# A change to a kernel

A Trainium2 kernel in Tile for eight cores. Each change is traced through the code before it is run; then its result is given, and at the end why.

## The inputs

From the reference program:

~~~python
kernel_name = 'mk_perceiver_d1_seqx_r2_3732ef'
~~~

The reference program's inputs, by name, type and shape, before any split over the cores:

~~~text
x: bfloat16 [64, 32, 512]
ctx_512: bfloat16 [64, 257, 256]
L0_xattn_Wq: bfloat16 [512, 512]
L0_xattn_Wkv: bfloat16 [1024, 256]
L0_xattn_Wo: bfloat16 [512, 512]
L0_attn_wq: bfloat16 [512, 512]
L0_attn_w_down: bfloat16 [512, 256]
L0_attn_wk_up: bfloat16 [256, 512]
L0_attn_wv_up: bfloat16 [256, 512]
L0_attn_wo: bfloat16 [512, 512]
L0_ffn_Wr: bfloat16 [512, 8]
L0_ffn_W1: bfloat16 [8, 512, 768]
L0_ffn_W2: bfloat16 [8, 768, 512]
L0_ffn_W3: bfloat16 [8, 512, 768]
~~~

## The kernel

This version passes the check below.

~~~python
import math
from contextlib import ExitStack
import ml_dtypes
import numpy as np
from concourse import mybir
from concourse.kernels.custom_comms.mesh import tile_mesh_allgather_device
BF = mybir.dt.bfloat16
F32 = mybir.dt.float32
ALU = mybir.AluOpType
ACT = mybir.ActivationFunctionType
AX = mybir.AxisListType
ALL = ("core_a", "core_b", "hbm")
NB, NQ, D, C, S, H, HD = 8, 32, 512, 256, 257, 16, 32
E, HID, CAP = 8, 768, 112
REST = 256 - CAP
NPRE = 3
NMID = 3
EPS = 1e-5
def input_shard_spec():
    return {"x": (ALL, None, None), "ctx_512": (ALL, None, None)}
def _consts():
    p = np.arange(128)
    ident = np.eye(128)
    tri = (p[:, None] <= p[None, :]).astype(np.float32)
    ones = np.ones((128, 128))
    iota = np.broadcast_to(1 + np.arange(256)[None, :], (128, 256))
    cb = np.concatenate([ident, tri, ones, iota], axis=1).astype(ml_dtypes.bfloat16)
    inv = (1.0 / 10000.0 ** (np.arange(0, HD, 2, dtype=np.float32) / HD)).astype(np.float32)
    ang = np.outer(np.arange(NQ, dtype=np.float32), inv)
    cos, sin = np.cos(ang), np.sin(ang)
    d = p % HD
    ct = cos[:, d // 2].T
    st = sin[:, d // 2].T * np.where(d % 2 == 0, -1.0, 1.0)[:, None]
    sc = 1.0 / math.sqrt(HD)
    bm = np.zeros((128, 4))
    bm[:4, :4] = np.eye(4)
    cf = np.concatenate([ct * sc, st * sc, ct, st, bm, np.full((128, 1), -0.5)], axis=1).astype(np.float32)
    return cb, cf
def kernel(tc, ins, outs):
    nc = tc.nc
    pe, act, dve, pool = nc.tensor, nc.scalar, nc.vector, nc.gpsimd
    out = outs[0]
    cb_np, cf_np = _consts()
    cb_d = nc.inline_tensor(cb_np, name="constb")
    cf_d = nc.inline_tensor(cf_np, name="constf")
    x_d = ins["x"].rearrange("b q d -> (b q) d").rearrange("(t p) d -> p t d", p=128)
    ctx_f = ins["ctx_512"].rearrange("b s c -> (b s) c")
    with ExitStack() as st:
        cst = st.enter_context(tc.sbuf_pool(name="cst", bufs=1))
        wp = st.enter_context(tc.sbuf_pool(name="wp", bufs=NPRE))
        stb = st.enter_context(ExitStack())
        bt = stb.enter_context(tc.sbuf_pool(name="bt", bufs=1))
        wk = stb.enter_context(tc.sbuf_pool(name="wk", bufs=2))
        sta = st.enter_context(ExitStack())
        at = sta.enter_context(tc.sbuf_pool(name="at", bufs=1, side="right"))
        wka = sta.enter_context(tc.sbuf_pool(name="wka", bufs=3, side="right"))
        wpt = sta.enter_context(tc.sbuf_pool(name="wpt", bufs=4, side="right"))
        psx = st.enter_context(tc.psum_pool(name="psx", bufs=1))
        ps = st.enter_context(tc.psum_pool(name="ps", bufs=2))
        ps2 = st.enter_context(tc.psum_pool(name="ps2", bufs=2))
        def bank(dt=F32):
            return ps.tile([128, 512 if dt == F32 else 1024], dt, name="bank", tag="bank")
        def bank2():
            return ps2.tile([128, 2, 512], F32, name="bank2", tag="bank2")
        X = [psx.tile([128, D], F32, name=f"X{t}") for t in range(2)]
        x_sb = cst.tile([128, 2, D], BF, name="x_sb")
        nc.sync.dma_start(out=x_sb[:], in_=x_d)
        cb = cst.tile([128, 640], BF, name="cb")
        nc.scalar.dma_start(out=cb[:], in_=cb_d[:, :])
        cf = cst.tile([128, 133], F32, name="cf")
        nc.scalar.dma_start(out=cf[:], in_=cf_d[:, :])
        WqT = at.tile([128, 4, D], BF, name="WqT")
        nc.sync.dma_start_transpose(out=WqT[:], in_=ins["L0_xattn_Wq"][:, :])
        Wk = at.tile([128, 4, C], BF, name="Wk")
        nc.scalar.dma_start(
            out=Wk[:], in_=ins["L0_xattn_Wkv"][0:D, :].rearrange("(g p) c -> p g c", p=128)
        )
        ctxT = at.tile([128, 2, 2064], BF, name="ctxT")
        WvT = at.tile([128, 2, D], BF, name="WvT")
        for k in range(2):
            nc.sync.dma_start_transpose(
                out=ctxT[:, :, k * 1024 : (k + 1) * 1024], in_=ctx_f[k * 1024 : (k + 1) * 1024, :]
            )
            if k == 0:
                nc.sync.dma_start_transpose(out=WvT[:], in_=ins["L0_xattn_Wkv"][D : 2 * D, :])
        ctxE = at.tile([8, C], BF, name="ctxE")
        nc.sync.dma_start(out=ctxE[:], in_=ctx_f[2048:2056, :])
        WoT = bt.tile([128, 4, D], BF, name="WoT")
        nc.sync.dma_start_transpose(out=WoT[:], in_=ins["L0_xattn_Wo"][:, :])
        def wload(nm, rows, cols):
            t = bt.tile([128, rows // 128, cols], BF, name="w_" + nm)
            nc.sync.dma_start(out=t[:], in_=ins[nm].rearrange("(k p) n -> p k n", p=128))
            return t
        wq = wload("L0_attn_wq", D, D)
        wku = wload("L0_attn_wk_up", C, D)
        wd = wload("L0_attn_w_down", D, C)
        wvu = wload("L0_attn_wv_up", C, D)
        wo = wload("L0_attn_wo", D, D)
        Wr = wload("L0_ffn_Wr", D, E)
        def wexp(e, wp):
            w1 = wp.tile([128, 4, HID], BF, name="w1")
            nc.sync.dma_start(out=w1[:], in_=ins["L0_ffn_W1"][e].rearrange("(k p) n -> p k n", p=128))
            w3 = wp.tile([128, 4, HID], BF, name="w3")
            nc.sync.dma_start(out=w3[:], in_=ins["L0_ffn_W3"][e].rearrange("(k p) n -> p k n", p=128))
            w2 = wp.tile([128, 6, D], BF, name="w2")
            nc.sync.dma_start(out=w2[:], in_=ins["L0_ffn_W2"][e].rearrange("(k p) n -> p k n", p=128))
            return w1, w3, w2
        wexps = {}
        for e in range(NPRE):
            wexps[e] = wexp(e, wp)
        ident = cb[:, 0:128]
        tri = cb[:, 128:256]
        ones = cb[:, 256:384]
        iota = cb[:, 384:640]
        cq, sq = cf[:, 0:32], cf[:, 32:64]
        csk = cf[:, 64:128].rearrange("p (a q) -> p a q", a=2)
        bmask = cf[0:4, 128:132]
        mhalf = cst.tile([128, 1], F32, name="mhalf")
        st.enter_context(
            tc.manual_schedule(
                engines={
                    mybir.EngineType.PE, mybir.EngineType.Activation,
                    mybir.EngineType.DVE, mybir.EngineType.Pool,
                }
            )
        )
        warm = at.tile([128, 512], BF, name="warm")
        dve.memset(warm[:], 0.0)
        pool.memset(mhalf[:], -0.5)
        wact = cst.tile([1, 8], BF, name="wact")
        def warmup(n):
            for _ in range(n):
                pw_ = bank()
                pe.matmul(pw_[:], lhsT=warm[:, 0:128], rhs=warm[:], start=True, stop=True)
        act.activation(out=wact[:], in_=warm[0:1, 0:8], func=ACT.Exp)
        warmup(13)
        def ln_stats(src, k):
            stt = k.tile([128, 6], F32, name="ln_st")
            dve.bn_stats(out=stt[:], in_=src)
            mv = k.tile([128, 2], F32, name="ln_mv")
            dve.bn_aggr(out=mv[:], in_=stt[:])
            rs = k.tile([128, 1], F32, name="ln_rs")
            ve = k.tile([128, 1], F32, name="ln_ve")
            dve.tensor_scalar(out=ve[:], in0=mv[:, 1:2], scalar1=EPS, scalar2=None, op0=ALU.add)
            pool.tensor_tensor(out=rs[:], in0=ve[:], in1=mhalf[:], op=ALU.pow)
            return mv, rs
        def ln_apply(src, dst, mv, rs):
            dve.tensor_scalar(
                out=dst, in0=src, scalar1=mv[:, 0:1], scalar2=rs[:], op0=ALU.subtract, op1=ALU.mult
            )
        def transpose4(src):
            pt = bank(BF)
            for c in range(4):
                pe.transpose(pt[:, c * 128 : (c + 1) * 128], src[:, c * 128 : (c + 1) * 128], ident)
            return pt
        ctxL = ctxT[:, :, 0:2056].rearrange("p c (b s) -> p c b s", b=NB)
        Vl = at.tile([128, 2, D], BF, name="Vl")
        PLm = at.tile([128, H, 4, NQ], BF, name="PLm")
        QtT = at.tile([128, 2, 2, 16, 4, NQ], BF, name="QtT")
        OT = at.tile([128, 4, 256], BF, name="OT")
        Vx = at.tile([128, NB, 2, D], BF, name="Vx")
        PLt = [at.tile([128, 4, 4], BF, name=f"PL{t}") for t in range(2)]
        Ps, sms, dgs, PTs = {}, {}, {}, {}
        xnT, QT = {}, {}
        def q_ln(t):
            mv, rs = ln_stats(x_sb[:, t, :], wka)
            xn = wka.tile([128, D], BF, name="xnq", bufs=2)
            ln_apply(x_sb[:, t, :], xn[:], mv, rs)
            pt = transpose4(xn)
            xnT[t] = wka.tile([128, 4, 128], BF, name="xnT", bufs=2)
            act.copy(out=xnT[t][:], in_=pt[:, 0:512].rearrange("p (c t) -> p c t", c=4))
        def q_proj(t):
            pq = bank()
            for g in range(4):
                for k in range(4):
                    pe.matmul(
                        pq[:, g * 128 : (g + 1) * 128], lhsT=WqT[:, k, g * 128 : (g + 1) * 128],
                        rhs=xnT[t][:, k, :], start=(k == 0), stop=(k == 3),
                    )
            QT[t] = wka.tile([128, 4, 128], BF, name="QT", bufs=2)
            p4 = pq[:].rearrange("p (g t) -> p g t", g=4)
            act.activation(out=QT[t][:], in_=p4, func=ACT.Copy, scale=1.0 / math.sqrt(HD))
        def q_fold(t, gp):
            tiles = [bank2(), bank2()]
            for gg in range(2):
                g = 2 * gp + gg
                for cc in range(2):
                    for i in range(4):
                        pe.matmul(
                            tiles[i // 2][:, i % 2, (2 * cc + gg) * 128 : (2 * cc + gg + 1) * 128],
                            lhsT=Wk[32 * i : 32 * i + 32, g, cc * 128 : (cc + 1) * 128],
                            rhs=QT[t][32 * i : 32 * i + 32, g, :],
                            start=True, stop=True, tile_position=(32 * i, 0),
                        )
            for i in range(4):
                o = QtT[:, t, :, 8 * gp : 8 * gp + 8, i, :]
                src = tiles[i // 2][:, i % 2, :].rearrange("p (c n q) -> p c n q", c=2, q=NQ)
                if i % 2 == 0:
                    dve.tensor_copy(out=o, in_=src)
                else:
                    act.copy(out=o, in_=src)
                if i == 1:
                    yield
            yield
        wqs = bt.tile([128, 4, D], BF, name="wqs")
        wkus = bt.tile([128, 2, D], BF, name="wkus")
        def swap_weights():
            for dst, src, nk in ((wqs, wq, 4), (wkus, wku, 2)):
                s4 = src[:].rearrange("p k (n two) -> p k n two", two=2)
                d4 = dst[:].rearrange("p k (n two) -> p k n two", two=2)
                for k in range(nk):
                    for a in range(2):
                        pool.tensor_copy(out=d4[:, k, :, a], in_=s4[:, k, :, 1 - a])
                    yield
        def last_keys():
            pt = bank(BF)
            for cc in range(2):
                pe.transpose(pt[:, cc * 8 : cc * 8 + 8], ctxE[:, cc * 128 : (cc + 1) * 128], cb[0:8, 0:8])
            dve.tensor_copy(
                out=ctxT[:, :, 2048:2056], in_=pt[:, 0:16].rearrange("p (c k) -> p c k", c=2)
            )
        def last_vals(t):
            pv = bank()
            for cc in range(2):
                pe.matmul(
                    pv[0:4, :], lhsT=ctxL[:, cc, 4 * t : 4 * t + 4, 256], rhs=WvT[:, cc, :],
                    start=(cc == 0), stop=(cc == 1),
                )
            act.copy(out=Vl[0:4, t, :], in_=pv[0:4, :])
        scs = {}
        def a_sc(b, gp):
            if gp == 0:
                Ps[b] = wka.tile([128, 4, S], BF, name="P")
                sms[b] = wka.tile([128, 8], F32, name="sm")
            sc = bank2()
            scs[b, gp] = sc
            for gg in range(2):
                g = 2 * gp + gg
                for cc in range(2):
                    pe.matmul(
                        sc[:, gg, 0:S], lhsT=QtT[:, b // 4, cc, 4 * g + b % 4, :, :],
                        rhs=ctxT[:, cc, b * S : (b + 1) * S], start=(cc == 0), stop=(cc == 1),
                    )
        def a_exp(b, gp):
            sc, sm = scs.pop((b, gp)), sms[b]
            dve.tensor_reduce(
                out=sm[:, 4 + 2 * gp : 6 + 2 * gp], in_=sc[:, :, 0:S], axis=AX.X, op=ALU.max, negate=True
            )
            for gg in range(2):
                g = 2 * gp + gg
                act.activation(
                    out=Ps[b][:, g, :], in_=sc[:, gg, 0:S], func=ACT.Exp,
                    bias=sm[:, 4 + g : 5 + g], accum_out=sm[:, g : g + 1],
                )
        def a_norm(b):
            rs = wka.tile([128, 4], F32, name="rs")
            dve.reciprocal(out=rs[:], in_=sms[b][:, 0:4])
            pool.tensor_tensor(out=PLt[b // 4][:, :, b % 4], in0=Ps[b][:, :, 256], in1=rs[:], op=ALU.mult)
            dg = wka.tile([128, 4, 128], BF, name="dg", bufs=2)
            pool.tensor_tensor(
                out=dg[:], in0=ident.unsqueeze(1).to_broadcast([128, 4, 128]),
                in1=rs[:].unsqueeze(2).to_broadcast([128, 4, 128]), op=ALU.mult,
            )
            dgs[b] = dg
        def a_trans(b):
            PTs[b] = wpt.tile([128, 2, 512], BF, name="PT")
            for kc in range(2):
                pp = bank()
                for g in range(4):
                    pe.matmul(
                        pp[:, g * 128 : (g + 1) * 128],
                        lhsT=Ps[b][:, g, kc * 128 : (kc + 1) * 128], rhs=dgs[b][:, g, :],
                        start=True, stop=True,
                    )
                if kc == 0:
                    dve.tensor_copy(out=PTs[b][:, kc, :], in_=pp[:])
                else:
                    act.copy(out=PTs[b][:, kc, :], in_=pp[:])
        def a_vproj(b):
            for kc in range(2):
                pv = bank()
                for cc in range(2):
                    pe.matmul(
                        pv[:], lhsT=ctxT[:, cc, b * S + kc * 128 : b * S + (kc + 1) * 128], rhs=WvT[:, cc, :],
                        start=(cc == 0), stop=(cc == 1),
                    )
                if kc == 0:
                    dve.tensor_copy(out=Vx[:, b, kc, :], in_=pv[:])
                else:
                    act.copy(out=Vx[:, b, kc, :], in_=pv[:])
        def a_last(t):
            pl = bank2()
            for a in range(2):
                for g in range(4):
                    pe.matmul(
                        pl[0:4, a, g * 128 : (g + 1) * 128], lhsT=PLt[t][:, g, :], rhs=ident, start=True, stop=True
                    )
            for bb in range(4):
                src = pl[0:4, bb % 2, :].rearrange("p (h q) -> p h q", h=H)
                o, m = PLm[0:4, :, bb, :], bmask[:, bb : bb + 1]
                if bb % 2 == 0:
                    dve.tensor_scalar(out=o, in0=src, scalar1=m, scalar2=None, op0=ALU.mult)
                else:
                    act.activation(out=o, in_=src, func=ACT.Copy, scale=m)
        def a_pv(t):
            po = bank()
            for g in range(4):
                for i in range(4):
                    h = 4 * g + i
                    pe.matmul(
                        po[32 * i : 32 * i + 32, g * 128 : (g + 1) * 128],
                        lhsT=Vl[:, t, 32 * h : 32 * h + 32], rhs=PLm[:, h, :, :],
                        start=True, stop=False, tile_position=(0, 32 * i),
                    )
                for bb in range(4):
                    b = 4 * t + bb
                    for kc in range(2):
                        for i in range(4):
                            h = 4 * g + i
                            pe.matmul(
                                po[32 * i : 32 * i + 32, g * 128 + bb * 32 : g * 128 + bb * 32 + 32],
                                lhsT=Vx[:, b, kc, 32 * h : 32 * h + 32],
                                rhs=PTs[b][:, kc, 32 * h : 32 * h + 32],
                                start=False, stop=(bb == 3 and kc == 1), tile_position=(0, 32 * i),
                            )
            act.copy(out=OT[:, :, t * 128 : (t + 1) * 128], in_=po[:].rearrange("p (g n) -> p g n", g=4))
        def a_out(t):
            pe.matmul(X[t][:], lhsT=ident, rhs=x_sb[:, t, :], start=True, stop=False)
            for g in range(4):
                pe.matmul(
                    X[t][:], lhsT=OT[:, g, t * 128 : (t + 1) * 128], rhs=WoT[:, g, :],
                    start=False, stop=(g == 3),
                )
        identf = cst.tile([128, 128], F32, name="identf")
        dve.tensor_copy(out=identf[:], in_=ident)
        def residual(t, keep):
            pe.matmul(X[t][:], lhsT=identf[:], rhs=keep[:], start=True, stop=False)
        def proj(p, w, rhs, nk, cols):
            for g in range(cols // 128):
                for k in range(nk):
                    pe.matmul(
                        p[:, g * 128 : (g + 1) * 128],
                        lhsT=w[:, k, g * 128 : (g + 1) * 128], rhs=rhs[:, k, :],
                        start=(k == 0), stop=(k == nk - 1),
                    )
        def sattn_half(t):
            mv, rs = ln_stats(X[t][:], wk)
            x1 = wk.tile([128, D], F32, name="x1")
            act.copy(out=x1[:], in_=X[t][:])
            yield
            xn = wk.tile([128, D], BF, name="xn")
            ln_apply(x1[:], xn[:], mv, rs)
            yield
            pt = transpose4(xn)
            yield
            xT = wk.tile([128, 4, 128], BF, name="xT")
            act.copy(out=xT[:], in_=pt[:, 0:512].rearrange("p (c t) -> p c t", c=4))
            yield
            pl = bank()
            proj(pl, wd, xT, 4, 256)
            pq = bank2()
            proj(pq[:, 0, :], wq, xT, 4, 512)
            yield
            lat = wk.tile([128, 2, 128], BF, name="lat")
            act.copy(out=lat[:], in_=pl[:, 0:256].rearrange("p (c t) -> p c t", c=2))
            qa = wk.tile([128, 2, 512], BF, name="qa")
            dve.tensor_tensor(
                out=qa[:, 0, :].rearrange("p (g q) -> p g q", q=32),
                in0=pq[:, 0, :].rearrange("p (g q) -> p g q", q=32),
                in1=cq.unsqueeze(1).to_broadcast([128, 16, 32]), op=ALU.mult,
            )
            proj(pq[:, 1, :], wqs, xT, 4, 512)
            yield
            qs_ = wk.tile([128, 512], BF, name="qs_")
            act.copy(out=qs_[:], in_=pq[:, 1, :])
            pool.tensor_tensor(
                out=qa[:, 1, :].rearrange("p (g q) -> p g q", q=32), in0=qs_[:].rearrange("p (g q) -> p g q", q=32),
                in1=sq.unsqueeze(1).to_broadcast([128, 16, 32]), op=ALU.mult,
            )
            pk = bank2()
            proj(pk[:, 0, :], wku, lat, 2, 512)
            proj(pk[:, 1, :], wkus, lat, 2, 512)
            yield
            ka = wk.tile([128, 2, 512], BF, name="ka")
            dve.tensor_tensor(
                out=ka[:].rearrange("p a (g q) -> p a g q", q=32),
                in0=pk[:].rearrange("p a (g q) -> p a g q", q=32),
                in1=csk.unsqueeze(2).to_broadcast([128, 2, 16, 32]), op=ALU.mult,
            )
            pv = bank()
            for k in range(2):
                pe.matmul(pv[:], lhsT=lat[:, k, :], rhs=wvu[:, k, :], start=(k == 0), stop=(k == 1))
            yield
            kT = wk.tile([128, 4, 128], BF, name="kT")
            dve.tensor_tensor(
                out=kT[:].rearrange("p g q -> p (g q)"), in0=ka[:, 0, :], in1=ka[:, 1, :], op=ALU.add
            )
            qT = wk.tile([128, 4, 128], BF, name="qT")
            dve.tensor_tensor(
                out=qT[:].rearrange("p g q -> p (g q)"), in0=qa[:, 0, :], in1=qa[:, 1, :], op=ALU.add
            )
            V = wk.tile([128, D], BF, name="V")
            act.copy(out=V[:], in_=pv[:])
            yield
            scp = [bank2(), bank2()]
            for ip in range(2):
                for g in range(4):
                    for j in range(4):
                        for ii in range(2):
                            i = 2 * ip + ii
                            pe.matmul(
                                scp[ip][32 * j : 32 * j + 32, ii, g * 32 : (g + 1) * 32],
                                lhsT=qT[32 * i : 32 * i + 32, g, 32 * j : 32 * j + 32],
                                rhs=kT[32 * i : 32 * i + 32, g, 32 * j : 32 * j + 32],
                                start=True, stop=True, tile_position=(32 * i, 32 * j),
                            )
            yield
            s4 = [scp[ip][:, :, 0:128].rearrange("p i (g k) -> p i g k", g=4) for ip in range(2)]
            shp = [128, 2, 4, 32]
            two = range(2)
            nm = [wk.tile([128, 2, 4], F32, name="nm2") for _ in two]
            sb = [wk.tile(shp, F32, name="sb") for _ in two]
            ex = [wk.tile(shp, F32, name="ex") for _ in two]
            sm = [wk.tile([128, 2, 4], F32, name="sm2") for _ in two]
            rs = [wk.tile([128, 2, 4], F32, name="rs2") for _ in two]
            Pn = [wk.tile(shp, BF, name="Pn") for _ in two]
            PT = wk.tile([128, 4, 4, 32], BF, name="PT2")
            for i in two:
                dve.tensor_reduce(out=nm[i][:], in_=s4[i], axis=AX.X, op=ALU.max)
            yield
            for i in two:
                dve.tensor_tensor(out=sb[i][:], in0=s4[i], in1=nm[i][:].unsqueeze(3).to_broadcast(shp), op=ALU.subtract)
                act.activation(out=ex[i][:], in_=sb[i][:], func=ACT.Exp)
            yield
            residual(t, x1)
            for i in two:
                dve.tensor_reduce(out=sm[i][:], in_=ex[i][:], axis=AX.X, op=ALU.add)
            yield
            for i in two:
                dve.reciprocal(out=rs[i][:], in_=sm[i][:])
            for i in two:
                dve.tensor_tensor(out=Pn[i][:], in0=ex[i][:], in1=rs[i][:].unsqueeze(3).to_broadcast(shp), op=ALU.mult)
            yield
            for i in two:
                dve.transpose(
                    out=PT[:, 2 * i : 2 * i + 2, :, :].rearrange("p i g k -> p (i g k)"),
                    in_=Pn[i][:].rearrange("p i g k -> p (i g k)"),
                )
            yield
            O2 = wk.tile([128, 4, 4, 32], BF, name="O2")
            pos_ = [bank2(), bank2()]
            for jp in range(2):
                for g in range(4):
                    for i in range(4):
                        for jj in range(2):
                            j = 2 * jp + jj
                            h = 4 * g + i
                            pe.matmul(
                                pos_[jp][32 * i : 32 * i + 32, jj, g * 32 : (g + 1) * 32],
                                lhsT=V[32 * j : 32 * j + 32, 32 * h : 32 * h + 32],
                                rhs=PT[32 * j : 32 * j + 32, i, g, :],
                                start=True, stop=True, tile_position=(32 * j, 32 * i),
                            )
            yield
            for jp in range(2):
                o = O2[:, :, 2 * jp : 2 * jp + 2, :].rearrange("p g j q -> p j g q")
                src = pos_[jp][:, :, 0:128].rearrange("p j (g q) -> p j g q", g=4)
                if jp == 0:
                    act.copy(out=o, in_=src)
                else:
                    dve.tensor_copy(out=o, in_=src)
            yield
            for g in range(4):
                pe.matmul(X[t][:], lhsT=O2[:, g, :, :], rhs=wo[:, g, :], start=False, stop=(g == 3))
            yield
        xn3 = cst.tile([128, 2, D], BF, name="xn3")
        x2 = [wk.tile([128, D], F32, name="x2") for _ in range(2)]
        mask = cst.tile([128, 2, E], BF, name="mask")
        comb = cst.tile([128, 2, E], BF, name="comb")
        posm = cst.tile([128, 2, E], F32, name="posm")
        onehot = cst.tile([128, 2, E, CAP], BF, name="onehot")
        flag = cst.tile([1, 1], mybir.dt.int32, name="flag")
        def route_half(t):
            mv, rs = ln_stats(X[t][:], wk)
            act.copy(out=x2[t][:], in_=X[t][:])
            yield
            ln_apply(x2[t][:], xn3[:, t, :], mv, rs)
            yield
            pt = transpose4(xn3[:, t, :])
            yield
            xT = wk.tile([128, 4, 128], BF, name="xT")
            act.copy(out=xT[:], in_=pt[:, 0:512].rearrange("p (c t) -> p c t", c=4))
            yield
            pl = bank()
            for k in range(4):
                pe.matmul(pl[:, 0:E], lhsT=xT[:, k, :], rhs=Wr[:, k, :], start=(k == 0), stop=(k == 3))
            yield
            m8 = wk.tile([128, 8], F32, name="m8")
            dve.max(out=m8[:], in_=pl[:, 0:E])
            dve.tensor_scalar(out=mask[:, t, :], in0=pl[:, 0:E], scalar1=m8[:, 1:2], scalar2=None, op0=ALU.is_ge)
            d = wk.tile([128, E], F32, name="ld")
            dve.tensor_scalar(out=d[:], in0=pl[:, 0:E], scalar1=m8[:, 0:1], scalar2=None, op0=ALU.subtract)
            ex = wk.tile([128, E], F32, name="lex")
            act.activation(out=ex[:], in_=d[:], func=ACT.Exp)
            yield
            pp = bank()
            if t == 0:
                pe.matmul(pp[:, 0:E], lhsT=tri, rhs=mask[:, 0, :], start=True, stop=True)
            else:
                pe.matmul(pp[:, 0:E], lhsT=ones, rhs=mask[:, 0, :], start=True, stop=False)
                pe.matmul(pp[:, 0:E], lhsT=tri, rhs=mask[:, 1, :], start=False, stop=True)
            residual(t, x2[t])
            yield
            dve.tensor_tensor(out=posm[:, t, :], in0=pp[:, 0:E], in1=mask[:, t, :], op=ALU.mult)
            for e in range(E):
                dve.tensor_scalar(
                    out=onehot[:, t, e, :], in0=iota[:, 0:CAP], scalar1=posm[:, t, e : e + 1], scalar2=None,
                    op0=ALU.is_equal,
                )
                if e == 3:
                    yield
            w = wk.tile([128, E], F32, name="lw")
            den = wk.tile([128, 1], F32, name="lden")
            dve.tensor_tensor(out=w[:], in0=ex[:], in1=mask[:, t, :], op=ALU.mult)
            dve.tensor_reduce(out=den[:], in_=w[:], axis=AX.X, op=ALU.add)
            rd = wk.tile([128, 1], F32, name="lrd")
            dve.reciprocal(out=rd[:], in_=den[:])
            dve.tensor_scalar(out=comb[:, t, :], in0=w[:], scalar1=rd[:], scalar2=None, op0=ALU.mult)
        def overflow_flag():
            pc = bank()
            for t in range(2):
                pe.matmul(pc[:, 0:E], lhsT=ones, rhs=mask[:, t, :], start=(t == 0), stop=(t == 1))
            mc = cst.tile([128, 1], F32, name="mc")
            dve.tensor_reduce(out=mc[:], in_=pc[:, 0:E], axis=AX.X, op=ALU.max)
            dve.tensor_scalar(out=flag[:], in0=mc[0:1, :], scalar1=float(CAP), scalar2=None, op0=ALU.is_gt)
        def chain(*gens):
            for g_ in gens:
                yield from g_
        q_ln(0)
        warmup(2)
        q_proj(0)
        q_ln(1)
        pool.memset(Vl[:], 0.0)
        pool.memset(PLm[:], 0.0)
        f0, f1 = q_fold(0, 0), q_fold(0, 1)
        next(f0)
        next(f0)
        next(f1)
        next(f1)
        a_sc(0, 0)
        a_exp(0, 0)
        q_proj(1)
        side = chain(q_fold(1, 0), q_fold(1, 1), swap_weights())
        s0 = None
        def step(n=1):
            for _ in range(n):
                next(side, None)
        def step0(n=1):
            if s0 is not None:
                for _ in range(n):
                    next(s0, None)
        for b in range(NB + 2):
            if b < NB:
                if b > 0:
                    a_sc(b, 0)
                    a_exp(b, 0)
                    step0()
                a_vproj(b)
                step()
                a_sc(b, 1)
                a_exp(b, 1)
                step0()
            if 0 < b <= NB:
                a_norm(b - 1)
            if b == NB:
                a_last(1)
            if b > 1:
                a_trans(b - 2)
            step0()
            step()
            if b == 1:
                last_keys()
            if b == 2:
                last_vals(0)
            if b == 3:
                last_vals(1)
            if b == 5:
                a_last(0)
                a_pv(0)
            if b == 6:
                a_out(0)
                s0 = chain(sattn_half(0), route_half(0))
        a_pv(1)
        step0(2)
        a_out(1)
        sta.close()
        wpr = st.enter_context(tc.sbuf_pool(name="wpr", bufs=NMID, reuse_waits="tile", side="right"))
        for e in range(NPRE, NPRE + NMID):
            wexps[e] = wexp(e, wpr)
        s1 = chain(sattn_half(1), route_half(1))
        done = object()
        while True:
            a_, b_ = next(s0, done), next(s1, done)
            if a_ is done and b_ is done:
                break
        act.activation(out=wact[:], in_=wact[:], func=ACT.Silu)
        overflow_flag()
        stb.close()
        wp2 = st.enter_context(tc.sbuf_pool(name="wp2", bufs=E - NPRE - NMID, reuse_waits="tile"))
        mo = st.enter_context(tc.sbuf_pool(name="mo", bufs=1, reuse_waits="tile"))
        wk = st.enter_context(tc.sbuf_pool(name="wkm", bufs=2, reuse_waits="tile"))
        for e in range(NPRE + NMID, E):
            wexps[e] = wexp(e, wp2)
        xgT = mo.tile([128, 4, E, CAP], BF, name="xgT")
        gate = mo.tile([CAP, E], F32, name="gate")
        scat = mo.tile([CAP, E, 2, 128], BF, name="scat")
        def gather(eg):
            for cp in range(2):
                pg = bank2()
                for cc in range(2):
                    c = 2 * cp + cc
                    for t in range(2):
                        pe.matmul(
                            pg[:, cc, 0 : 4 * CAP], lhsT=xn3[:, t, c * 128 : (c + 1) * 128],
                            rhs=onehot[:, t, 4 * eg : 4 * eg + 4, :].rearrange("p e s -> p (e s)"),
                            start=(t == 0), stop=(t == 1),
                        )
                    o = xgT[:, c, 4 * eg : 4 * eg + 4, :].rearrange("p e s -> p (e s)")
                    if cc == 0:
                        dve.tensor_copy(out=o, in_=pg[:, cc, 0 : 4 * CAP])
                    else:
                        act.copy(out=o, in_=pg[:, cc, 0 : 4 * CAP])
        def gates():
            pgt = bank()
            for e in range(E):
                for t in range(2):
                    pe.matmul(
                        pgt[0:CAP, e : e + 1], lhsT=onehot[:, t, e, :], rhs=comb[:, t, e : e + 1],
                        start=(t == 0), stop=(t == 1),
                    )
            dve.tensor_copy(out=gate[:], in_=pgt[0:CAP, 0:E])
        def scatter(e):
            pt = bank(BF)
            for ee in range(2):
                for t in range(2):
                    k = 2 * ee + t
                    pe.transpose(pt[0:CAP, k * 128 : (k + 1) * 128], onehot[:, t, e + ee, :], ident)
            dve.tensor_copy(
                out=scat[:, e : e + 2, :, :].rearrange("p e t n -> p (e t n)"), in_=pt[0:CAP, 0:512]
            )
        aTs, ys = {}, {}
        def ffn1(e, hh):
            w1, w3, _ = wexps[e]
            if hh == 0:
                aTs[e] = wk.tile([128, 6, CAP], BF, name="aT")
            p2 = bank2()
            for a, w_ in enumerate((w1, w3)):
                for m in range(3):
                    hc = 3 * hh + m
                    for k in range(4):
                        pe.matmul(
                            p2[:, a, m * CAP : (m + 1) * CAP],
                            lhsT=w_[:, k, hc * 128 : (hc + 1) * 128], rhs=xgT[:, k, e, :],
                            start=(k == 0), stop=(k == 3),
                        )
            sl = wk.tile([128, 3 * CAP], BF, name="sl")
            act.activation(out=sl[:], in_=p2[:, 0, 0 : 3 * CAP], func=ACT.Silu)
            dve.tensor_tensor(
                out=aTs[e][:, 3 * hh : 3 * hh + 3, :].rearrange("p m s -> p (m s)"),
                in0=sl[:], in1=p2[:, 1, 0 : 3 * CAP], op=ALU.mult,
            )
        def ffn2(e):
            py = bank()[0:CAP, :]
            for hc in range(6):
                pe.matmul(py, lhsT=aTs[e][:, hc, :], rhs=wexps[e][2][:, hc, :], start=(hc == 0), stop=(hc == 5))
            ys[e] = wk.tile([CAP, D], BF, name="y")
            act.activation(out=ys[e][:], in_=py, func=ACT.Copy, scale=gate[:, e : e + 1])
        def ffn3(e):
            for t in range(2):
                pe.matmul(X[t][:], lhsT=scat[:, e, t, :], rhs=ys[e][:], start=False, stop=(e == E - 1))
        def overflow():
            for t in range(2):
                xo = wk.tile([128, D], F32, name="xo", bufs=1)
                dve.tensor_copy(out=xo[:], in_=X[t][:])
                residual(t, xo)
            blocks = [(o, min(128, REST - o)) for o in range(0, REST, 128)]
            for e in range(E):
                w1, w3, w2 = wexps[e]
                oh = wk.tile([128, 2, REST], BF, name="oh", bufs=1)
                for t in range(2):
                    dve.tensor_scalar(
                        out=oh[:, t, :], in0=iota[:, CAP:256], scalar1=posm[:, t, e : e + 1], scalar2=None,
                        op0=ALU.is_equal,
                    )
                xg = wk.tile([128, 4, REST], BF, name="xg", bufs=1)
                for c in range(4):
                    pg = bank()
                    for t in range(2):
                        pe.matmul(
                            pg[:, 0:REST], lhsT=xn3[:, t, c * 128 : (c + 1) * 128], rhs=oh[:, t, :],
                            start=(t == 0), stop=(t == 1),
                        )
                    dve.tensor_copy(out=xg[:, c, :], in_=pg[:, 0:REST])
                aT = wk.tile([128, 6, REST], BF, name="aTo", bufs=1)
                for hc in range(6):
                    ph = bank()
                    pg = bank()
                    for p_, w_ in ((ph, w1), (pg, w3)):
                        for k in range(4):
                            pe.matmul(
                                p_[:, 0:REST], lhsT=w_[:, k, hc * 128 : (hc + 1) * 128], rhs=xg[:, k, :],
                                start=(k == 0), stop=(k == 3),
                            )
                    sl = wk.tile([128, REST], BF, name="slo", bufs=1)
                    act.activation(out=sl[:], in_=ph[:, 0:REST], func=ACT.Silu)
                    dve.tensor_tensor(out=aT[:, hc, :], in0=sl[:], in1=pg[:, 0:REST], op=ALU.mult)
                for bi, (o, n) in enumerate(blocks):
                    pgt = bank()
                    for t in range(2):
                        pe.matmul(
                            pgt[0:n, 0:1], lhsT=oh[:, t, o : o + n], rhs=comb[:, t, e : e + 1],
                            start=(t == 0), stop=(t == 1),
                        )
                    gt = wk.tile([128, 1], F32, name="gto", bufs=1)
                    dve.tensor_copy(out=gt[0:n, :], in_=pgt[0:n, 0:1])
                    ptr = bank(BF)
                    for t in range(2):
                        pe.transpose(ptr[0:n, t * 128 : (t + 1) * 128], oh[:, t, o : o + n], ident)
                    so = wk.tile([128, 256], BF, name="so", bufs=1)
                    dve.tensor_copy(out=so[0:n, :], in_=ptr[0:n, 0:256])
                    py = bank()
                    for hc in range(6):
                        pe.matmul(
                            py[0:n, :], lhsT=aT[:, hc, o : o + n], rhs=w2[:, hc, :], start=(hc == 0), stop=(hc == 5)
                        )
                    yo = wk.tile([128, D], BF, name="yo", bufs=1)
                    act.activation(out=yo[0:n, :], in_=py[0:n, :], func=ACT.Copy, scale=gt[0:n, :])
                    for t in range(2):
                        pe.matmul(
                            X[t][:], lhsT=so[0:n, t * 128 : (t + 1) * 128], rhs=yo[0:n, :],
                            start=False, stop=(e == E - 1 and bi == len(blocks) - 1),
                        )
        gather(0)
        gates()
        for e in range(E + 1):
            if e < E:
                ffn1(e, 0)
            if e > 0:
                ffn2(e - 1)
            if e < E:
                ffn1(e, 1)
            if e > 0:
                ffn3(e - 1)
            if e == 0:
                gather(1)
            if e < 4:
                scatter(2 * e)
        fv = nc.values_load(
            flag[0:1, 0:1],
            engines=(
                mybir.EngineType.PE, mybir.EngineType.Activation, mybir.EngineType.DVE,
                mybir.EngineType.Pool, mybir.EngineType.SP,
            ),
            min_val=0, max_val=1,
        )
        with tc.If(fv != 0):
            overflow()
        mine = mo.tile([128, 2, D], BF, name="mine")
        act.copy(out=mine[:, 0, :], in_=X[0][:])
        dve.tensor_copy(out=mine[:, 1, :], in_=X[1][:])
        every = mo.tile([128, 8, 2 * D], BF, name="every")
        tile_mesh_allgather_device(
            tc, every[:], mine[:].rearrange("p t d -> p (t d)"), "R p f -> S p R f",
            replica_groups=[list(range(8))],
        )
        o_d = out.rearrange("b q d -> (b q) d").rearrange("(r t p) d -> p r t d", r=8, t=2)
        ev = every[:].rearrange("p r (t d) -> p r t d", t=2)
        for r in range(8):
            (nc.sync if r % 2 else nc.scalar).dma_start(out=o_d[:, r], in_=ev[:, r])
~~~

## The check

Each version is built for the chip and then run in the instruction-level simulator with its race detector on. The run must end, and the outputs must be finite and agree with the reference within bounds. A version can fail by a data race, a semaphore race, a deadlock, NaN or inf, wrong values, a read of memory that it has not written, or a refusal by the build. The simulator fills memory that was never written with NaN and refuses most reads of bytes that still belong to an earlier tile. Tile gives a tile its slot at its first write; tiles of one tag take their slots in the order in which the code first writes them, while other ready work may be reordered; a deadlock over slots is found when the kernel is built. The race detector takes semaphore waits and drains, with what follows from them, as order. Queue order serves between TensorE's matmuls and transposes, except in the row-tile case below; on another engine it does not order a compute instruction's write after an earlier compute instruction's read, whatever the distance. It also counts as data races, when nothing orders them, two engines on one PSUM bank and 32-partition quadrant, reads included; two matmuls from different row tiles of one tiling mode into one bank and quadrant; and two Pool instructions in which different Q7 cores both read or both write the same 16 partitions, the cores being counted from each operand's start partition. A wait on an engine's compute instruction covers its earlier compute instructions. Most reads of SBUF or PSUM bytes last written under another tensor's name are refused, padding included.

## Change 1, to the kernel above

~~~diff
--- before.py
+++ after.py
@@ -180,28 +180,36 @@
             QT[t] = wka.tile([128, 4, 128], BF, name="QT", bufs=2)
             p4 = pq[:].rearrange("p (g t) -> p g t", g=4)
             act.activation(out=QT[t][:], in_=p4, func=ACT.Copy, scale=1.0 / math.sqrt(HD))
-        def q_fold(t, gp):
-            tiles = [bank2(), bank2()]
+        def q_fold(t, gp, rows):
+            tl = {}
+            if len(rows) == 4:
+                b2 = bank2()
+                tl[0], tl[1] = b2[:, 0, :], b2[:, 1, :]
+            for i in rows:
+                if i not in tl:
+                    tl[i] = bank()[:]
             for gg in range(2):
                 g = 2 * gp + gg
                 for cc in range(2):
-                    for i in range(4):
+                    for i in rows:
                         pe.matmul(
-                            tiles[i // 2][:, i % 2, (2 * cc + gg) * 128 : (2 * cc + gg + 1) * 128],
+                            tl[i][:, (2 * cc + gg) * 128 : (2 * cc + gg + 1) * 128],
                             lhsT=Wk[32 * i : 32 * i + 32, g, cc * 128 : (cc + 1) * 128],
                             rhs=QT[t][32 * i : 32 * i + 32, g, :],
                             start=True, stop=True, tile_position=(32 * i, 0),
                         )
-            for i in range(4):
+            for i in rows:
                 o = QtT[:, t, :, 8 * gp : 8 * gp + 8, i, :]
-                src = tiles[i // 2][:, i % 2, :].rearrange("p (c n q) -> p c n q", c=2, q=NQ)
+                src = tl[i].rearrange("p (c n q) -> p c n q", c=2, q=NQ)
                 if i % 2 == 0:
                     dve.tensor_copy(out=o, in_=src)
                 else:
                     act.copy(out=o, in_=src)
-                if i == 1:
+        def q_fold_steps():
+            for gp in range(2):
+                for ip in range(2):
+                    q_fold(1, gp, (2 * ip, 2 * ip + 1))
                     yield
-            yield
         wqs = bt.tile([128, 4, D], BF, name="wqs")
         wkus = bt.tile([128, 2, D], BF, name="wkus")
         def swap_weights():
@@ -255,13 +263,16 @@
         def a_norm(b):
             rs = wka.tile([128, 4], F32, name="rs")
             dve.reciprocal(out=rs[:], in_=sms[b][:, 0:4])
+            dgs[b] = dg = wka.tile([128, 4, 128], BF, name="dg", bufs=2)
+            if b == NB - 1:
+                for g in range(4):
+                    dve.tensor_scalar(out=dg[:, g, :], in0=ident, scalar1=rs[:, g : g + 1], scalar2=None, op0=ALU.mult)
+            else:
+                pool.tensor_tensor(
+                    out=dg[:], in0=ident.unsqueeze(1).to_broadcast([128, 4, 128]),
+                    in1=rs[:].unsqueeze(2).to_broadcast([128, 4, 128]), op=ALU.mult,
+                )
             pool.tensor_tensor(out=PLt[b // 4][:, :, b % 4], in0=Ps[b][:, :, 256], in1=rs[:], op=ALU.mult)
-            dg = wka.tile([128, 4, 128], BF, name="dg", bufs=2)
-            pool.tensor_tensor(
-                out=dg[:], in0=ident.unsqueeze(1).to_broadcast([128, 4, 128]),
-                in1=rs[:].unsqueeze(2).to_broadcast([128, 4, 128]), op=ALU.mult,
-            )
-            dgs[b] = dg
         def a_trans(b):
             PTs[b] = wpt.tile([128, 2, 512], BF, name="PT")
             for kc in range(2):
@@ -303,6 +314,7 @@
                 else:
                     act.activation(out=o, in_=src, func=ACT.Copy, scale=m)
         def a_pv(t):
+            pe.matmul(X[t][:], lhsT=ident, rhs=x_sb[:, t, :], start=True, stop=False)
             po = bank()
             for g in range(4):
                 for i in range(4):
@@ -325,16 +337,13 @@
                             )
             act.copy(out=OT[:, :, t * 128 : (t + 1) * 128], in_=po[:].rearrange("p (g n) -> p g n", g=4))
         def a_out(t):
-            pe.matmul(X[t][:], lhsT=ident, rhs=x_sb[:, t, :], start=True, stop=False)
             for g in range(4):
                 pe.matmul(
                     X[t][:], lhsT=OT[:, g, t * 128 : (t + 1) * 128], rhs=WoT[:, g, :],
                     start=False, stop=(g == 3),
                 )
-        identf = cst.tile([128, 128], F32, name="identf")
-        dve.tensor_copy(out=identf[:], in_=ident)
         def residual(t, keep):
-            pe.matmul(X[t][:], lhsT=identf[:], rhs=keep[:], start=True, stop=False)
+            pe.matmul(X[t][:], lhsT=ident, rhs=keep[:], start=True, stop=False)
         def proj(p, w, rhs, nk, cols):
             for g in range(cols // 128):
                 for k in range(nk):
@@ -345,7 +354,7 @@
                     )
         def sattn_half(t):
             mv, rs = ln_stats(X[t][:], wk)
-            x1 = wk.tile([128, D], F32, name="x1")
+            x1 = wk.tile([128, D], BF, name="x1")
             act.copy(out=x1[:], in_=X[t][:])
             yield
             xn = wk.tile([128, D], BF, name="xn")
@@ -360,6 +369,7 @@
             proj(pl, wd, xT, 4, 256)
             pq = bank2()
             proj(pq[:, 0, :], wq, xT, 4, 512)
+            proj(pq[:, 1, :], wqs, xT, 4, 512)
             yield
             lat = wk.tile([128, 2, 128], BF, name="lat")
             act.copy(out=lat[:], in_=pl[:, 0:256].rearrange("p (c t) -> p c t", c=2))
@@ -369,8 +379,6 @@
                 in0=pq[:, 0, :].rearrange("p (g q) -> p g q", q=32),
                 in1=cq.unsqueeze(1).to_broadcast([128, 16, 32]), op=ALU.mult,
             )
-            proj(pq[:, 1, :], wqs, xT, 4, 512)
-            yield
             qs_ = wk.tile([128, 512], BF, name="qs_")
             act.copy(out=qs_[:], in_=pq[:, 1, :])
             pool.tensor_tensor(
@@ -414,7 +422,6 @@
                                 rhs=kT[32 * i : 32 * i + 32, g, 32 * j : 32 * j + 32],
                                 start=True, stop=True, tile_position=(32 * i, 32 * j),
                             )
-            yield
             s4 = [scp[ip][:, :, 0:128].rearrange("p i (g k) -> p i g k", g=4) for ip in range(2)]
             shp = [128, 2, 4, 32]
             two = range(2)
@@ -427,7 +434,6 @@
             PT = wk.tile([128, 4, 4, 32], BF, name="PT2")
             for i in two:
                 dve.tensor_reduce(out=nm[i][:], in_=s4[i], axis=AX.X, op=ALU.max)
-            yield
             for i in two:
                 dve.tensor_tensor(out=sb[i][:], in0=s4[i], in1=nm[i][:].unsqueeze(3).to_broadcast(shp), op=ALU.subtract)
                 act.activation(out=ex[i][:], in_=sb[i][:], func=ACT.Exp)
@@ -461,7 +467,6 @@
                                 rhs=PT[32 * j : 32 * j + 32, i, g, :],
                                 start=True, stop=True, tile_position=(32 * j, 32 * i),
                             )
-            yield
             for jp in range(2):
                 o = O2[:, :, 2 * jp : 2 * jp + 2, :].rearrange("p g j q -> p j g q")
                 src = pos_[jp][:, :, 0:128].rearrange("p j (g q) -> p j g q", g=4)
@@ -474,19 +479,27 @@
                 pe.matmul(X[t][:], lhsT=O2[:, g, :, :], rhs=wo[:, g, :], start=False, stop=(g == 3))
             yield
         xn3 = cst.tile([128, 2, D], BF, name="xn3")
-        x2 = [wk.tile([128, D], F32, name="x2") for _ in range(2)]
+        x2 = [wk.tile([128, D], BF, name="x2") for _ in range(2)]
         mask = cst.tile([128, 2, E], BF, name="mask")
         comb = cst.tile([128, 2, E], BF, name="comb")
         posm = cst.tile([128, 2, E], F32, name="posm")
         onehot = cst.tile([128, 2, E, CAP], BF, name="onehot")
         flag = cst.tile([1, 1], mybir.dt.int32, name="flag")
+        hz = cst.tile([128, 512], BF, name="hz")
+        pool.memset(hz[:], 0.0)
+        def hot(n):
+            for _ in range(n):
+                pw_ = bank()
+                pe.matmul(pw_[:], lhsT=hz[:, 0:128], rhs=hz[:], start=True, stop=True)
         def route_half(t):
             mv, rs = ln_stats(X[t][:], wk)
             act.copy(out=x2[t][:], in_=X[t][:])
+            hot(6 * t)
             yield
             ln_apply(x2[t][:], xn3[:, t, :], mv, rs)
             yield
             pt = transpose4(xn3[:, t, :])
+            hot(2 * t)
             yield
             xT = wk.tile([128, 4, 128], BF, name="xT")
             act.copy(out=xT[:], in_=pt[:, 0:512].rearrange("p (c t) -> p c t", c=4))
@@ -494,6 +507,7 @@
             pl = bank()
             for k in range(4):
                 pe.matmul(pl[:, 0:E], lhsT=xT[:, k, :], rhs=Wr[:, k, :], start=(k == 0), stop=(k == 3))
+            hot(2 * t)
             yield
             m8 = wk.tile([128, 8], F32, name="m8")
             dve.max(out=m8[:], in_=pl[:, 0:E])
@@ -510,10 +524,11 @@
                 pe.matmul(pp[:, 0:E], lhsT=ones, rhs=mask[:, 0, :], start=True, stop=False)
                 pe.matmul(pp[:, 0:E], lhsT=tri, rhs=mask[:, 1, :], start=False, stop=True)
             residual(t, x2[t])
+            hot(4 * t)
             yield
             dve.tensor_tensor(out=posm[:, t, :], in0=pp[:, 0:E], in1=mask[:, t, :], op=ALU.mult)
             for e in range(E):
-                dve.tensor_scalar(
+                (pool if t == 0 else dve).tensor_scalar(
                     out=onehot[:, t, e, :], in0=iota[:, 0:CAP], scalar1=posm[:, t, e : e + 1], scalar2=None,
                     op0=ALU.is_equal,
                 )
@@ -542,15 +557,12 @@
         q_ln(1)
         pool.memset(Vl[:], 0.0)
         pool.memset(PLm[:], 0.0)
-        f0, f1 = q_fold(0, 0), q_fold(0, 1)
-        next(f0)
-        next(f0)
-        next(f1)
-        next(f1)
+        q_fold(0, 0, range(4))
+        q_fold(0, 1, range(4))
         a_sc(0, 0)
         a_exp(0, 0)
         q_proj(1)
-        side = chain(q_fold(1, 0), q_fold(1, 1), swap_weights())
+        side = chain(q_fold_steps(), swap_weights())
         s0 = None
         def step(n=1):
             for _ in range(n):
@@ -559,39 +571,40 @@
             if s0 is not None:
                 for _ in range(n):
                     next(s0, None)
-        for b in range(NB + 2):
+        for b in range(NB + 1):
+            if 0 < b < NB:
+                a_sc(b, 0)
+                a_exp(b, 0)
+            step0()
+            if b > 0:
+                a_norm(b - 1)
             if b < NB:
-                if b > 0:
-                    a_sc(b, 0)
-                    a_exp(b, 0)
-                    step0()
                 a_vproj(b)
                 step()
+                step0()
                 a_sc(b, 1)
                 a_exp(b, 1)
-                step0()
-            if 0 < b <= NB:
-                a_norm(b - 1)
+            step0()
+            if b == 5:
+                a_pv(0)
             if b == NB:
                 a_last(1)
-            if b > 1:
-                a_trans(b - 2)
+            if b > 0:
+                a_trans(b - 1)
+            step()
             step0()
-            step()
             if b == 1:
                 last_keys()
             if b == 2:
                 last_vals(0)
             if b == 3:
                 last_vals(1)
+            if b == 4:
+                a_last(0)
             if b == 5:
-                a_last(0)
-                a_pv(0)
-            if b == 6:
                 a_out(0)
                 s0 = chain(sattn_half(0), route_half(0))
         a_pv(1)
-        step0(2)
         a_out(1)
         sta.close()
         wpr = st.enter_context(tc.sbuf_pool(name="wpr", bufs=NMID, reuse_waits="tile", side="right"))
@@ -600,7 +613,7 @@
         s1 = chain(sattn_half(1), route_half(1))
         done = object()
         while True:
-            a_, b_ = next(s0, done), next(s1, done)
+            a_, b_ = next(s1, done), next(s0, done)
             if a_ is done and b_ is done:
                 break
         act.activation(out=wact[:], in_=wact[:], func=ACT.Silu)
@@ -680,7 +693,7 @@
                 pe.matmul(X[t][:], lhsT=scat[:, e, t, :], rhs=ys[e][:], start=False, stop=(e == E - 1))
         def overflow():
             for t in range(2):
-                xo = wk.tile([128, D], F32, name="xo", bufs=1)
+                xo = wk.tile([128, D], BF, name="xo", bufs=1)
                 dve.tensor_copy(out=xo[:], in_=X[t][:])
                 residual(t, xo)
             blocks = [(o, min(128, REST - o)) for o in range(0, REST, 128)]
@@ -741,7 +754,6 @@
                             start=False, stop=(e == E - 1 and bi == len(blocks) - 1),
                         )
         gather(0)
-        gates()
         for e in range(E + 1):
             if e < E:
                 ffn1(e, 0)
@@ -752,6 +764,7 @@
             if e > 0:
                 ffn3(e - 1)
             if e == 0:
+                gates()
                 gather(1)
             if e < 4:
                 scatter(2 * e)
~~~

### Trace

1. The hunks, in order.
 - `q_fold` takes `rows`. Four rows use one `bank2` tile for rows 0 and 1 plus two `bank` tiles. Two rows use two `bank` tiles. `q_fold_steps` yields four times.
 - `a_norm` writes `dg` before `PLt`, and on DVE for b = 7.
 - The `X[t]` opening matmul moves from `a_out` to `a_pv`.
 - `identf` goes; `residual` uses bf16 `ident`, and `x1`, `x2`, `xo` become BF.
 - `sattn_half`: both q projections share a step, and four yields go.
 - `hz` and `hot(n)` are new; `hot` writes unread `bank` tiles in `route_half(1)`.
 - The `onehot` build for t = 0 moves to Pool.
 - The main loop runs NB + 1 trips with `a_trans(b - 1)`; the `a_last(0)`, `a_pv(0)` and `step0` places move.
 - The tail loop advances `s1` before `s0`; `gates()` moves after `ffn1(0, 1)`.

2. `q_fold` banks. Do two row tiles share a bank? A `bank2` tile is [128, 2, 512] fp32, two 2 KiB banks, so `b2[:, 0, :]` and `b2[:, 1, :]` are separate banks; rows 2 and 3 get one bank each. In the two-row form each row has its own bank. The Trainium skill's PSUM page says different row tiles may not write one bank at the same time; here each row owns one. When rows (2, 3) follow rows (0, 1) in the same slots, the DVE or ACT copy stands between as the reader that releases the slot. Columns `(2*cc+gg)*128` reach 512, and the read splits 512 = 2·8·32, so the layout of `QtT` is unchanged.

3. Is `QtT` for t = 1 complete before `a_sc(4, 0)`? `step()` runs twice per trip: b = 0 does (gp 0, rows 0,1) and (0, rows 2,3); b = 1 does gp 1. Calls 5 to 10, in b = 2 to 4, run the six swap steps. `wqs` and `wkus` are therefore written before `s0` starts at the end of b = 5.

4. The attention loop. For b = 1: `a_norm(0)` reads `sms[0]`, filled by both `a_exp` calls in or before trip 0; `a_trans(0)` follows with `dgs[0]`. `PT` has four slots: b = 1..4 fill PT 0..3. At b = 5 `a_pv(0)` is written before `a_trans(4)`, so the fifth PT waits for readers already issued. `a_last(0)` at b = 4 follows `a_norm(3)`, so `PLt[0]` has all four columns. At b = 8: `a_norm(7)`, `a_last(1)`, `a_trans(7)`, then `a_pv(1)` reads PT 4..7 and the new `PLm`; `a_pv(0)` read the old `PLm` at b = 5. `last_keys` at b = 1 precedes any use of columns 2048:2056. `P` needs two live tiles of three and `dg` one of two. The order holds.

5. `X[t]` opening. Does anything clear its bits between `a_pv` and `a_out`? `X0` and `X1` are tiles of the `psx` pool in their own banks, and the matmuls between go to `ps`. First touch is still `start=True`, and `x_sb` is loaded.

6. Slots held across yields: could `bank` or `bank2` starve? One fact about slots is needed first. In the passing code, three `step0` calls at b = 7 leave `pt` held, and b = 8 runs `a_trans(6)` with two `bank` tiles in turn. So one held tile leaves the other slot usable repeatedly.
 New trips, with `s0` steps numbered:
 - b = 6: #1 stats, #2 apply, #3 `pt` held, `a_trans(5)` cycles the other slot, #4 `xT` frees it.
 - b = 7: #5 `pl` and `pq` held; `a_vproj(7)` cycles one bank; #6 frees both and holds `pk`; `a_sc(7, 1)` takes the other `bank2`; #7 frees `pk`, holds `pv`; `a_trans(6)` cycles; #8 frees `pv`.
 - b = 8: #9 takes both `bank2` and reads them within the step; #10 residual; `a_last(1)` takes one `bank2`; #11 `Pn`.

7. The tail loop, `s1` first.
 - Trip 2: `s0` uses both `bank2` for `pos_` and reads them in the step; `s1` holds none.
 - Trip 5: `s1` holds `pl`, `pq`; `s0` only applies.
 - Trip 6: `s1` frees these and holds `pk`; `s0` takes `pt`.
 - Trip 7: `s1` takes `pv`, so both `bank` slots are held; the next instruction group is the `xT` copy of `s0`, which frees `pt` with no allocation before it.
 - Trip 8: `pv` is freed, then `s0` takes `pl`.
 - Trip 9: `s1` takes both `bank2` while `s0` holds only `pl`.
 - Trip 10: `s0` takes `pp`, freed in trip 11; trip 12 ends `s0`.
 The route steps of `s1` then run alone. `hot(2)` or `hot(4)` beside one held tile cycles the free slot, released by a PE matmul with no reader. No cycle over slots appears.

8. `hz`. It is memset on Pool when `hot` is defined, long before any `hot` call, and lives in `cst`, which never closes; `warm` sits in `at`, closed at `sta.close()`, and `hot` does not use it. The space is 1 KiB added against `identf` (512 bytes) and halved `x1`, `x2` tiles, so there is no growth.

9. Pool `tensor_scalar`. Are its operands legal? `iota`, `posm` and `onehot` are all SBUF, start at partition 0 and span 128 partitions, so each core serves the same 16 in every operand, and PSUM is not touched. `posm` comes from DVE and is tracked as a tile. The integers 1 to 112 are exact in BF.
 The DVE form of `dg` reads `rs` as an fp32 [128, 1] scalar written by `reciprocal`; the same tile dependency gives the semaphore.

10. Merged `sattn_half` steps. Does a removed yield drop a wait? Yields only place code; the waits come from tile accesses. `scp` is read after all its matmuls, `O2` after `pos_`. In `scp`, bank `ii` of tile `ip` takes only row tile 32·(2ip+ii), and `pos_` likewise by j, so rows stay apart. `qs_` reads `pq[:, 1, :]` after the projection one step earlier.

11. `gates()`. The first `gate` reader is `ffn2(0)` in trip e = 1; `gates` is in trip 0, after `comb` is complete. `scatter(0)` also precedes `ffn3(0)`.

12. Values. `residual` now multiplies bf16 identity by bf16 data, an exact copy of a rounded value. The residual stream is rounded twice to bf16 (relative up to 2^-8), beside a bf16 `mine` at the end. A router near-tie could flip, but `xn3` was already bf16. The bounds are not printed; the size is that of roundings already present.

13. Weighing. No ordering, slot or initialisation fault was found. The riskiest new access is the pair of `bank` slots both held in tail trip 7, closed by the `xT` copy of `s0` issued before any further `bank()`. The remaining doubt is the bf16 residual against unseen bounds. The forecast is a pass.

Verdict before the run: it passes the check (chance of passing: 82 in 100).

### Result

The version passed the check.

## Why change 1 passed

A near version deadlocked:

~~~text
concourse.bass_interp.DeadlockException: Deadlock detected!
Tile bank2_1107 (needed by I-1108, InstMatmult from kernel.py::306) is waiting for a slot of tag 'bank2' (without tag= or offset=, a tile's tag is its name) of pool 'ps2' (bufs=2); all of that tag's slots are held by bank2_1018, bank2_1019.
If the tiles on a line above must be live at the same time, raise bufs= for their tag or give some of them another tag.
Core 0, ins I-1109, InstMatmult from kernel.py::306 deadlocked waiting for instruction I-1108, InstMatmult from kernel.py::306 to start in instruction I-1109
[cut]
~~~

From that version to this one:

~~~diff
--- before.py
+++ after.py
@@ -423,5 +423,4 @@
                                 start=True, stop=True, tile_position=(32 * i, 32 * j),
                             )
-            yield
             s4 = [scp[ip][:, :, 0:128].rearrange("p i (g k) -> p i g k", g=4) for ip in range(2)]
             shp = [128, 2, 4, 32]
@@ -436,5 +435,4 @@
             for i in two:
                 dve.tensor_reduce(out=nm[i][:], in_=s4[i], axis=AX.X, op=ALU.max)
-            yield
             for i in two:
                 dve.tensor_tensor(out=sb[i][:], in0=s4[i], in1=nm[i][:].unsqueeze(3).to_broadcast(shp), op=ALU.subtract)
@@ -470,5 +468,4 @@
                                 start=True, stop=True, tile_position=(32 * j, 32 * i),
                             )
-            yield
             for jp in range(2):
                 o = O2[:, :, 2 * jp : 2 * jp + 2, :].rearrange("p g j q -> p j g q")
~~~

`bank2` has two slots, and each `sattn_half` takes both at `scp = [bank2(), bank2()]`. They come free only after the `dve.tensor_tensor` subtraction that builds `sb`. The weakest place is loop trip b = 8. `s0` starts at the end of b = 5 and advances four times in each of b = 6 and 7, so the first `step0()` of b = 8 is its step 9, which allocates `scp`. One more `step0()` runs before `a_last(1)`, which needs a `bank2`.

In this version, matmuls, maxima and subtraction all belong to step 9, so both slots' readers are already issued.

The near version has a `yield` after the `scp` matmuls and another after the maxima. Step 9 then stops at the matmuls, step 10 at the maxima, and the subtraction falls in step 11, after `a_last(1)`. Under `manual_schedule`, PE waits for a slot, while DVE has the `tensor_scalar` of `a_last` ahead of the subtraction: a cycle. The message reports a matmul's `bank2_1107` waiting on `bank2_1018` and `bank2_1019`; counted from the hunk headers, line 306 is the `pe.matmul` of `a_last`, and the holders' adjacent numbers fit `scp = [bank2(), bank2()]`, the only pair held when an `a_last` is issued. By count, dropping either of these two yields alone would also suffice (not run).

The deciding rule, slots held until their readers are done, comes from the code and the message. The build of the near version gives no program.

On a chip. No chip run of this version is shown, and a pass in the simulator leaves that open.

The trace in hindsight. Step 6 decided it: "#9 takes both `bank2` and reads them within the step", with #10 before `a_last(1)`, recounts correctly as four `step0()` per trip at b = 6 and 7 and two before `a_last(1)` at b = 8. Step 13 ranks the tail-trip pair of `bank` slots as riskiest; the near run broke at a `bank2` wait instead, which step 6 had closed without saying that the removed yields keep it closed. Step 10 treats those yields only as to waits. The pass settles the doubt of step 12 about the bf16 residual against unprinted bounds, for these inputs.

To carry over. When generator steps interleave with a loop under a manual schedule, count which step holds all the slots of a tag at each outside allocation, and check that its releasing reads are issued before that allocation.
